# A change to a kernel

A Trainium2 kernel in raw Bass. Each change is traced through the code before it is run; then its result is given, and at the end why.

## The inputs

The reference program's inputs, by name, type and shape:

~~~text
L0_attn_x: float32 [4, 512, 128]
L0_attn_Wq: float32 [128, 128]
L0_attn_Wk: float32 [128, 128]
L0_attn_Wv: float32 [128, 128]
L0_attn_Wo: float32 [128, 128]
L0_ffn_gate_w: float32 [8, 128]
L0_ffn_gate_bias: float32 [8]
L0_ffn_w1: float32 [8, 256, 128]
L0_ffn_w2: float32 [8, 128, 256]
L0_ffn_w3: float32 [8, 256, 128]
L0_ffn_sw1: float32 [256, 128]
L0_ffn_sw2: float32 [128, 256]
L0_ffn_sw3: float32 [256, 128]
L0_c: float32 [4, 128]
L0_wmod: float32 [128, 768]
L1_attn_ln_g: float32 [128]
L1_attn_ln_b: float32 [128]
L1_attn_Wq: float32 [128, 128]
L1_attn_bq: float32 [128]
L1_attn_Wk: float32 [128, 128]
L1_attn_bk: float32 [128]
L1_attn_Wv: float32 [128, 128]
L1_attn_bv: float32 [128]
L1_attn_Wp: float32 [128, 128]
L1_attn_Wo: float32 [128, 128]
L1_attn_bo: float32 [128]
L1_attn_u_bias: float32 [16, 8]
L1_attn_v_bias: float32 [16, 8]
L1_ffn_router_w: float32 [64, 128]
L1_ffn_correction_bias: float32 [64]
L1_ffn_up_w: float32 [64, 128, 64]
L1_ffn_down_w: float32 [64, 64, 128]
L1_ffn_shared_up_w: float32 [128, 256]
L1_ffn_shared_down_w: float32 [256, 128]
L1_c: float32 [4, 128]
L1_wmod: float32 [128, 768]
~~~

## The kernel

This version passes the check below. Parts that the changes do not touch are left out, as marked.

~~~python
from collections import namedtuple
from contextlib import ExitStack
import numpy as np
import concourse.bass as bass
from concourse import mybir
P = 128
F32 = mybir.dt.float32
F32R = mybir.dt.float32r
BF16 = mybir.dt.bfloat16
U32 = mybir.dt.uint32
ALU = mybir.AluOpType
ACT = mybir.ActivationFunctionType
AX_X = mybir.AxisListType.X
B, T, D = 4, 512, 128
NTOK = B * T
# ... lines 16 to 24 left out
class Cfg:
    def __init__(self, rel):
        self.rel = rel
        self.scale = float(DH) ** -0.5
        self.E = 64 if rel else 8
        self.up = 1 if rel else 2
        self.units = 32 if rel else 16
def wait_past(eng, sem, value):
    if isinstance(value, int) and value <= 0:
        return
    eng.wait_ge(sem, value)
def add_layernorm(nc, name, src, dst, mul, add, centre, mean_w, ident, eps, counts, dst_hi=None, dst_lo=None, wt=None, wt_out=None, wt_view=lambda ap: ap, wt_bias=None):
    with ExitStack() as ctx:
        sb = lambda n, s, d=F32: ctx.enter_context(nc.sbuf_tensor(f"{name}_{n}", s, d))
        cent_ps = ctx.enter_context(nc.psum_tensor(f"{name}_cent", [P, B, T], F32))
        rstd_ps = ctx.enter_context(nc.psum_tensor(f"{name}_rstd", [P, B, T], F32))
        sq, scaled, norm = (sb(n, [P, B, T]) for n in ("sq", "scaled", "norm"))
        std, rstd = sb("std", [P, B, NB]), sb("rstd_sb", [P, B, NB])
        names = ("centered", "squared", "var_ready", "std_ready", "scaled", "rstd_ready", "rstd_spread", "norm_ready", "out_ready")
        names += (("hi_ready", "lo_ready") if dst_hi is not None else ()) + (("wt_ready",) if wt is not None else ())
        sem, base = {}, {}
        for n in names:
            sem[n], base[n] = counts.setdefault(n, (None, 0))
            if sem[n] is None:
                sem[n] = nc.alloc_semaphore(f"ln_{n}")
# ... lines 50 to 58 left out
        def _(pe):
            def center(b):
                pe.matmul(cent_ps[:, b, :], centre, src[:, tokens(b)], start=True, stop=True).then_inc(sem["centered"], 1)
            def variance(b):
                wait(pe, "squared", b + 1)
                for t in range(NB):
                    mm = pe.matmul(rstd_ps[:, b, t:t + 1], sq[:, b, t * P:(t + 1) * P], mean_w, start=True, stop=True, skip_group_check=True)
                mm.then_inc(sem["var_ready"], 1)
            def spread(b):
                wait(pe, "rstd_ready", b + 1)
                for t in range(NB):
                    mm = pe.matmul(rstd_ps[:, b, t * P:(t + 1) * P], rstd[:, b, t:t + 1].broadcast_to([P, P]), ident, start=True, stop=True, skip_group_check=True)
                mm.then_inc(sem["rstd_spread"], 1)
            def project(b):
                wait(pe, "out_ready", b + 1)
                for t in range(NB):
                    lo = b * T + t * P
                    mm = pe.matmul(wt_ps(b)[:, t, :], dst[:, lo:lo + P], wt, start=True, stop=True, skip_group_check=True)
# ... lines 77 to 91 left out
        def _(act):
# ... lines 93 to 95 left out
            def root(b):
                wait(act, "var_ready", b + 1)
                act.activation(std[:, b, :], rstd_ps[:, b, 0:NB], ACT.Sqrt, bias=eps[:, 0:1]).then_inc(sem["std_ready"], 1)
            def shift(b):
                wait(act, "norm_ready", b + 1)
                act.activation(dst[:, tokens(b)], norm[:, b, :], ACT.Identity, bias=add(b), scale=1.0).then_inc(sem["out_ready"], 1)
# ... lines 102 to 110 left out
        def _(ve):
# ... lines 112 to 114 left out
            def scale(b):
                wait(ve, "squared", b + 1)
                ve.tensor_scalar(scaled[:, b, :], cent_ps[:, b, :], mul(b), None, ALU.mult).then_inc(sem["scaled"], 1)
            def high(b):
                wait(ve, "out_ready", b + 1)
                ve.tensor_copy(dst_hi[:, tokens(b)], dst[:, tokens(b)]).then_inc(sem["hi_ready"], 1)
# ... lines 121 to 128 left out
            for b in range(B):
# ... lines 130 to 133 left out
                wait(ve, "scaled", b + 1)
                ve.tensor_tensor(norm[:, b, :], scaled[:, b, :], rstd_ps[:, b, :], ALU.mult).then_inc(sem["norm_ready"], 1)
                if dst_hi is not None and b > 0:
                    high(b - 1)
                if wt is not None and b > 1:
                    read_product(b - 2)
            if dst_hi is not None:
                high(B - 1)
# ... lines 142 to 145 left out
        def _(pool):
            if dst_lo is not None:
                for b in range(B):
                    wait(pool, "hi_ready", b + 1)
                    pool.tensor_tensor(dst_lo[:, tokens(b)], dst[:, tokens(b)], dst_hi[:, tokens(b)].bitcast(F32), ALU.subtract).then_inc(sem["lo_ready"], 1)
def add_modulation(nc, layers, start_sync, start_vector, start_gpsimd):
    with ExitStack() as ctx:
        sem = lambda n: nc.alloc_semaphore(f"mod_{n}")
        loaded, silu_ready, made, copied, step = sem("ld"), sem("silu"), sem("mm"), sem("cp"), sem("step")
        tiles = []
        for k, (cT, wmod, mod) in enumerate(layers):
            tiles.append((
                ctx.enter_context(nc.sbuf_tensor(f"mod_c{k}", [P, B], F32)),
                ctx.enter_context(nc.sbuf_tensor(f"mod_s{k}", [P, B], F32)),
                ctx.enter_context(nc.sbuf_tensor(f"mod_w{k}", [P, 6 * D], F32)),
                ctx.enter_context(nc.sbuf_tensor(f"mod_sg{k}", [P, 2, B], F32)),
                ctx.enter_context(nc.sbuf_tensor(f"mod_mg{k}", [P, 2, B], F32)),
                ctx.enter_context(nc.psum_tensor(f"mod_p{k}", [P, 6, B], F32)),
# ... lines 164 to 167 left out
        def _(sp):
            for (cT, wmod, _), t in zip(layers, tiles):
                sp.dma_start(t[0][:], cT).then_inc(loaded, 16)
                sp.dma_start(t[2][:], wmod).then_inc(loaded, 16)
            start_sync(sp)
# ... lines 173 to 188 left out
        def _(ve):
            start_vector(ve)
            for k, ((_, _, mod), t) in enumerate(zip(layers, tiles)):
                ve.wait_ge(made, k + 1)
                ve.tensor_copy(mod[:], t[5][:]).then_inc(copied, 1)
                ve.wait_ge(copied, k + 1)
                sg, mg = t[3], t[4]
                gates = mod[:, 2::3, :]
                gains = mod[:, 1::3, :]
                ve.tensor_scalar(sg[:], gates, 0.0, 2.0, ALU.is_ge, ALU.mult).then_inc(step, 1)
                ve.tensor_scalar(mg[:], gates, -1.0, None, ALU.mult).then_inc(step, 1)
# ... lines 200 to 203 left out
                ve.scalar_tensor_tensor(out=gates, in0=sg[:], scalar=-1.0, in1=mg[:], op0=ALU.add, op1=ALU.mult).then_inc(step, 1)
def add_attention(nc, cfg, xT, hT, vall, qz, diag, wp_all, wp_all_loaded, gate, consts, dram):
    rel = cfg.rel
    name = "rel" if rel else "cau"
    with ExitStack() as ctx:
        sb = lambda n, s, d=F32: ctx.enter_context(nc.sbuf_tensor(f"{name}_{n}", s, d))
        sem = lambda n: nc.alloc_semaphore(f"{name}_{n}")
        ps = ctx.enter_context(nc.psum_tensor(f"{name}_ps", [P, 8, T], F32))
        S = lambda i: ps[:, i, :]
        BANK_A, BANK_B, BANK_T = ps[:, 4, :], ps[:, 5, :], lambda j: ps[:, 6 + j % 2, :]
# ... lines 214 to 255 left out
        if rel:
            with nc.Block() as setup:
                @setup.sync
                def _(sp):
                    sp.dma_start(cols[:], dram["cols"]).then_inc(once, 16)
# ... lines 261 to 264 left out
                def _(ve):
                    ve.wait_ge(wp_all_loaded, 16)
                    for g in range(NG):
# ... lines 268 to 271 left out
                        ve.scalar_tensor_tensor(out=wp_all[:, g, :], in0=wp_hi[:].bitcast(F32), scalar=consts["neg_lo_k"],
                                                in1=raw, op0=ALU.mult, op1=ALU.add).then_inc(wp_split, 1)
# ... lines 274 to 276 left out
                    ve.tensor_scalar(gbo[:], gate, cols[:, 4, 0:1], None, ALU.mult).then_inc(bias_step, 1)
                    ve.tensor_copy(bks[:], cols[:, 3, :])
                    ve.wait_ge(bias_step, 3)
                    ve.tensor_scalar(bqu[:], rot1[:, 0:NG], cfg.scale, None, ALU.mult)
                    ve.tensor_scalar(bqv[:], rot2[:, 0:NG], cfg.scale, None, ALU.mult)
                    for b in range(B):
                        s = slice(b * T, (b + 1) * T)
                        ve.tensor_scalar(xT[:, s], xT[:, s], gbo[:, b:b + 1], None, ALU.add)
        block = ctx.enter_context(nc.Block())
        def loop(eng, body):
            def two(m):
                for p in range(2):
                    body(2 * m + p, p, isinstance(m, int) and 2 * m + p == NIT - 1)
# ... lines 290 to 299 left out
        def _(sp):
            def load_wqk(n):
                wait_past(sp, proj_ready, 2 * n)
                sp.dma_start(wqk[:], dram["wqk"][bass.ds(n % NG, 1)].rearrange("o p (k m) -> p (o k) m", k=2)).then_inc(wqk_loaded, 16)
            def load_wp(n):
                wait_past(sp, g_ready, HG * n)
                sp.dma_start(wp[:].bitcast(F32), wp_all[:, bass.ds(n % NG, 1), :].bitcast(F32).rearrange(
                    "p o (h k m) -> p (o h) k m", h=HG, k=2)).then_inc(wp_loaded, 16)
            def place_queries(n, p):
                sp.wait_ge(q_stacked, n + 1)
                for h in range(HG):
                    r = slice(h * QW, (h + 1) * QW)
                    sp.dma_start(qz[p][r, h, :].bitcast(F32), qst[r, :].bitcast(F32)).then_inc(placed[p], 16)
            def body(n, p, last):
                wait_past(sp, pv_ready, n)
                sp.dma_start(vcur[:], vall[:, bass.ds((n // NG) * NB, NB), bass.ds((n % NG) * HG, HG), :]).then_inc(v_loaded, 16)
                if not (isinstance(n, int) and n + 2 >= NIT):
                    load_wqk(n + 2)
                if not rel and not last:
                    place_queries(n + 1, 1 - p)
                wait_past(sp, wo_done, n)
                sp.dma_start(wo[:], dram["wo"][bass.ds(n % NG, 1)].rearrange("o p m -> p (o m)")).then_inc(wo_loaded, 16)
                if rel and not last:
# ... lines 323 to 329 left out
            loop(sp, body)
        @block.tensor
        def _(pe):
            def project(n):
                pe.wait_ge(wqk_loaded, 16 * (n + 1))
                wait_past(pe, q_scaled, NPROJ * n)
                if rel and not (isinstance(n, int) and n == 0):
# ... lines 337 to 339 left out
                batch = hT[:, bass.ds((n // NG) * T, T)]
# ... lines 341 to 350 left out
            def diagonal(n, h, i, last=False):
                if i == 0:
                    pe.wait_ge(g_summed, HG * n + h + 1)
                    if h == 2 and not last:
# ... lines 355 to 358 left out
                bank, g = ps[:, 4 + i % 2, :], gT[:, h % 2, :]
                pe.matmul(bank[:, 0:w], g[:, d:d + P], consts["pe"][:, T + d:T + d + w], start=True, stop=True,
                          skip_group_check=True)
                pe.matmul(bank[:, DIAG:DIAG + w], g[:, d + 1:d + P + 1], consts["pe"][:, d:d + w], start=True, stop=True,
                          skip_group_check=True).then_inc(lu_ready, 1)
            def scores(n, p, h, i):
# ... lines 365 to 370 left out
                q, k = qz[p][:, h, d:e], kst[p]
                if not rel:
                    w = max(e, 2 * P)
                    pe.matmul(S(i)[:, 0:w], q, k[:, 0:w], start=True, stop=False, skip_group_check=True)
                    pe.matmul(S(i)[:, d:e], consts["ident_bf"], consts["causal"], start=False, stop=True,
                              skip_group_check=True).then_inc(scores_ready, 1)
                    return
                g = gT[:, h % 2, :]
                mm = pe.matmul(S(i), q, k[:], start=True, stop=False, skip_group_check=True)
                if i > 0:
                    mm = pe.matmul(S(i)[:, 0:d], g[:, d:e], consts["pe"][:, T:T + d], start=False, stop=False, skip_group_check=True)
                if i < NB - 1:
                    mm = pe.matmul(S(i)[:, e + 1:T], g[:, d + 1:e + 1], consts["pe"][:, e + 1:T], start=False, stop=False,
                                   skip_group_check=True)
                mm.then_inc(scores_ready, 1)
            def transposes(n, h, j):
# ... lines 387 to 391 left out
                for i in range(0 if rel else j, NB):
                    tr = pe.transpose(BANK_T(j)[:, i * P:(i + 1) * P], probs[:, h % 2, i, j * P:(j + 1) * P], consts["ident"])
                tr.then_inc(turned, 1)
            def values(n, last=False):
# ... lines 396 to 398 left out
                if not rel and not last:
# ... lines 400 to 403 left out
                for j in range(NB):
                    i0 = 0 if rel else j * P
                    for h in range(HG):
                        mm = pe.matmul(BANK_O[h * QW:(h + 1) * QW, i0:T], vcur[:, j, h, :], pT[:, h, j, i0:T],
                                       start=(j == 0), stop=(j == NB - 1), skip_group_check=True)
                mm.then_inc(pv_ready, 1)
            def sums(n):
                pe.wait_ge(o_copied, n + 1)
                for i in range(NB):
                    mm = pe.matmul(BANK_R[:, i * HG:(i + 1) * HG], o_sb[:, i * P:(i + 1) * P], consts["pick"],
                                   start=True, stop=True, skip_group_check=True)
                mm.then_inc(sums_ready, 1)
            def spread_recips(n):
                pe.wait_ge(recip_spread, n + 1)
                for i in range(NB):
                    mm = pe.matmul(BANK_R[:, i * P:(i + 1) * P], spread[:, i * HG:(i + 1) * HG, :].rearrange("p h q -> p (h q)"),
                                   consts["ident"], start=True, stop=True, skip_group_check=True)
# ... lines 421 to 425 left out
            def body(n, p, last):
                first = isinstance(n, int) and n == 0
                for h in range(HG):
                    before = (n - 1, HG - 1) if h == 0 else (n, h - 1)
                    after = (n + 1, 0) if h == HG - 1 else (n, h + 1)
                    turn = h > 0 or not first
                    tail = not first and h == 1
                    if rel:
                        diagonal(n, h, 0, last)
                        diagonal(n, h, 1)
                        scores(n, p, h, 0)
                        if tail:
                            values(n - 1, last)
# ... lines 439 to 445 left out
                        if not (h == HG - 1 and last):
# ... lines 447 to 452 left out
                        if h == 1 and not last:
# ... lines 454 to 460 left out
                    else:
                        for j in range(NB):
                            if turn:
                                transposes(*before, j)
                            if j % 2 and not (h == HG - 1 and last):
                                for i in (j - 1, j):
                                    scores(after[0], 1 - p if h == HG - 1 else p, after[1], i)
                        if h == 0:
                            if not last:
                                project(n + 1)
                            if not first:
                                values(n - 1, last)
                        elif not first:
# ... lines 474 to 488 left out
        def _(act):
            def read(dst, bank, bias, scale):
                if bias is None:
                    ins = act.activation(dst[:], bank, ACT.Copy, scale=scale)
                else:
                    ins = act.activation(dst[:], bank, ACT.Identity, bias=bias, scale=scale)
                ins.then_inc(q_scaled, 1)
            def read_projections(n):
# ... lines 497 to 500 left out
                if rel:
                    wait_past(act, a_stacked, n)
                    read(as_, BANK_A, bqv[:, bass.ds(g, 1)], cfg.scale)
                read(qs, BANK_A, bqu[:, bass.ds(g, 1)] if rel else None, cfg.scale)
                act.wait_ge(proj_ready, 2 * n + 2)
                read(ks, BANK_B, bks[:, bass.ds(g, 1)] if rel else None, 1.0)
            def exp(n, h, i):
# ... lines 508 to 512 left out
                act.activation(probs[:, h % 2, i, 0:w], S(i)[:, 0:w], ACT.Exp, bias=negmax[:, h, i:i + 1],
                               scale=-1.0 if rel else 1.0).then_inc(exp_ready, 1)
            def copy(n, h, j):
                if h == 0 and j == ACT_COPIES[0]:
                    wait_past(act, pv_ready, n)
                i0 = 0 if rel else j * P
                act.wait_ge(turned, HG * NB * n + NB * h + j + 1)
                act.copy(pT[:, h, j, i0:T], BANK_T(j)[:, i0:T]).then_inc(copied_by_act, 1)
            def copy_values(n):
                act.wait_ge(pv_ready, n + 1)
                wait_past(act, o_normed, n)
                act.copy(o_sb[:], BANK_O).then_inc(o_copied, 1)
            def body(n, p, last):
                first = isinstance(n, int) and n == 0
                for h in range(HG):
                    before = (n - 1, HG - 1) if h == 0 else (n, h - 1)
                    turn = h > 0 or not first
# ... lines 530 to 532 left out
                    for i in range(NB):
                        if rel and i == 3 and h == 1 and not last:
                            read_projections(n + 1)
                        exp(n, h, i)
                        if h == 1 and i == (0 if rel else 2) and not first:
                            copy_values(n - 1)
                        for j in after_exp.get(i, ()):
                            if turn and j in ACT_COPIES:
                                copy(*before, j)
                    if not rel and h == 0 and not last:
# ... lines 543 to 545 left out
            for j in ACT_COPIES:
                copy(NIT - 1, HG - 1, j)
            copy_values(NIT - 1)
        @block.vector
        def _(ve):
            def stack_queries(n, p):
# ... lines 552 to 554 left out
                ve.scalar_tensor_tensor(out=qst[:], in0=q_hi[:].bitcast(F32), scalar=consts["neg_lo_q"],
                                        in1=qs[:], op0=ALU.mult, op1=ALU.add).then_inc(q_stacked, 1)
            def stack_keys(n, p):
                ve.wait_ge(rounded, NPROJ * (n + 1))
                wait_past(ve, scores_ready, HG * NB * (n - 1))
                ve.scalar_tensor_tensor(out=kst[p][:], in0=k_hi[:].bitcast(F32), scalar=consts["neg_lo_k"],
                                        in1=ks[:], op0=ALU.mult, op1=ALU.add).then_inc(k_stacked, 1)
            def stack_positions(n):
                ve.wait_ge(rounded, NPROJ * n + 1)
                wait_past(ve, g_ready, HG * n)
                ve.scalar_tensor_tensor(out=ast[:], in0=a_hi[:].bitcast(F32), scalar=consts["neg_lo_q"],
                                        in1=as_[:], op0=ALU.mult, op1=ALU.add).then_inc(a_stacked, 1)
            def copy(n, h, j):
                wait_past(ve, pv_ready, n)
                i0 = 0 if rel else j * P
                ve.wait_ge(turned, HG * NB * n + NB * h + j + 1)
                ve.tensor_copy(pT[:, h, j, i0:T], BANK_T(j)[:, i0:T]).then_inc(copied_by_dve, 1)
            def rotate(n, h):
                ve.wait_ge(g_ready, HG * n + h + 1)
                wait_past(ve, g_summed, HG * n + h)
                ve.tensor_tensor(rot1[:], BANK_A, consts["cos"], ALU.mult).then_inc(rotated, 1)
                ve.tensor_tensor(rot2[:], BANK_B, consts["sin"], ALU.mult).then_inc(rotated, 1)
            def mask(n, h, i):
                base = HG * NB * n + NB * h
                w = min(DIAG, T - i * P)
                d, bank = slice(i * P, i * P + w), ps[:, 4 + i % 2, :]
                ve.wait_ge(lu_ready, base + i + 1)
                wait_past(ve, max_ready, base + i + 1 - NB)
                ve.tensor_tensor(diag[:, i, d], bank[:, 0:w], consts["lower"][:, 0:w], ALU.mult).then_inc(lower_masked, 1)
                ve.wait_ge(lower_masked, base + i + 1)
                ve.sem_inc(ve_passed, 1)
                ve.copy_predicated(diag[:, i, d], consts["upper"][:, 0:w], bank[:, DIAG:DIAG + w]).then_inc(diag_masked, 1)
            def maximum(n, h, i):
# ... lines 588 to 591 left out
                if rel:
                    ve.wait_ge(diag_masked, base + i + 1)
                    ve.sem_inc(ve_passed, 1)
# ... lines 595 to 604 left out
            def normalise(n):
                ve.wait_ge(spread_ready, n + 1)
                wait_past(ve, wo_done, n)
                ve.tensor_tensor(o_norm[:], o_sb[:], BANK_R, ALU.mult).then_inc(o_normed, 1)
            def add_to_x(n):
                ve.wait_ge(wo_done, n + 1)
                wait_past(ve, x_added, n)
                s = bass.ds((n // NG) * T, T)
                ve.scalar_tensor_tensor(out=xT[:, s], in0=BANK_O, scalar=gate[:, bass.ds(n // NG, 1)],
                                        in1=xT[:, s], op0=ALU.mult, op1=ALU.add).then_inc(x_added, 1)
            def body(n, p, last):
                first = isinstance(n, int) and n == 0
                for h in range(HG):
                    before = (n - 1, HG - 1) if h == 0 else (n, h - 1)
                    after = (n + 1, 0) if h == HG - 1 else (n, h + 1)
                    tail = not first and h == 1
                    stack = not last
                    if rel:
# ... lines 623 to 626 left out
                        mask(n, h, 3)
                        maximum(n, h, 1)
                        if tail:
                            reciprocals(n - 1)
                        if not (h == HG - 1 and last):
                            rotate(*after)
                        maximum(n, h, 2)
                        if tail:
                            normalise(n - 1)
                        maximum(n, h, 3)
                        if tail:
                            add_to_x(n - 1)
                        if stack and h == 2:
                            stack_positions(n + 1)
                            stack_queries(n + 1, 1 - p)
                        if stack and h == 3:
                            stack_keys(n + 1, 1 - p)
                    else:
                        if h > 0 or not first:
                            copy(*before, 1)
                        if h == 0 and not (isinstance(n, int) and n < 2):
                            add_to_x(n - 2)
                        if stack and h == 1:
# ... lines 650 to 662 stand in the diff
            stack_keys(0, 0)
            if rel:
                rotate(0, 0)
            else:
                for i in range(NB):
                    maximum(0, 0, i)
            loop(ve, body)
            for j in DVE_COPIES:
                copy(NIT - 1, HG - 1, j)
            if not rel:
                add_to_x(NIT - 2)
            reciprocals(NIT - 1)
            normalise(NIT - 1)
            add_to_x(NIT - 1)
        @block.gpsimd
        def _(pool):
            def high(n, k, dst, src):
                pool.wait_ge(q_scaled, NPROJ * n + k + 1)
                wait_past(pool, k_stacked if k == NPROJ - 1 else q_stacked, n)
                if rel and k == 0:
                    wait_past(pool, a_stacked, n)
                pool.sem_inc(pool_passed, 1)
                pool.tensor_copy(dst[:], src[:]).then_inc(rounded, 1)
            def high_queries(n):
                if rel:
                    high(n, 0, a_hi, as_)
                high(n, NPROJ - 2, q_hi, qs)
            def high_keys(n):
                high(n, NPROJ - 1, k_hi, ks)
# ... lines 692 to 695 left out
            def body(n, p, last):
                for h in range(HG):
                    if rel and not (h == HG - 1 and last):
                        sum_rotated(*((n + 1, 0) if h == HG - 1 else (n, h + 1)))
                    if h == (1 if rel else 0) and not last:
                        high_queries(n + 1)
                    if h == (2 if rel else 0) and not last:
# ... lines 703 to 708 left out
Router = namedtuple("Router", "load zero turn activate copy_turned choose ready")
def make_router(nc, ctx, cfg, logits, CT, turned_bank, consts, dram):
    E, NT, name = cfg.E, NTOK // P, "r1" if cfg.rel else "r0"
    G, GE = 8, 8
    BIG = 3e38
    sb = lambda n, s, d=F32: ctx.enter_context(nc.sbuf_tensor(f"{name}_{n}", s, d))
    sem = lambda n: nc.alloc_semaphore(f"{name}_{n}")
    bias = sb("bias", [P, E])
# ... lines 717 to 719 left out
    stack = sb("stack", [P, NT, P], F32R)
    if cfg.rel:
# ... lines 722 to 727 left out
    loaded, act_ready, step = sem("ld"), sem("act"), sem("st")
# ... lines 729 to 731 left out
    def load(sp):
        sp.dma_start(bias[:], dram["bias"]).then_inc(loaded, 16)
    def zero(pool):
        pool.memset(stack[:].bitcast(F32), 0.0).then_inc(in_ready, 1)
        if cfg.rel:
            pool.memset(masked[:], 0.0).then_inc(in_ready, 1)
    def turn(pe):
        pe.wait_ge(stacked, 2)
        for t in range(NT):
            if t % NB == 0:
                wait_past(pe, ready, t // NB - 1)
            tr = pe.transpose(turned_bank(t // NB)[:, (t % NB) * P:(t % NB + 1) * P], stack[:, t, :].bitcast(F32), consts["ident"])
            if t % NB == NB - 1:
                tr.then_inc(turned, 1)
    def activate(act):
        if cfg.rel:
            act.activation(score[:], logits[:], ACT.Sigmoid).then_inc(act_ready, 1)
        else:
            act.wait_ge(step, 2)
            act.activation(rep[:], biased[:], ACT.Exp).then_inc(act_ready, 1)
    def copy_turned(act):
        for b in range(B):
            act.wait_ge(turned, b + 1)
            act.copy(CT[:, b * T:(b + 1) * T], turned_bank(b)).then_inc(ready, 1)
    def choose(ve):
# ... lines 757 to 762 left out
        ve.wait_ge(in_ready, 1 + cfg.rel)
        if not cfg.rel:
            chain(ve.tensor_reduce(red[:], logits[:], AX_X, ALU.max))
            chain(ve.tensor_tensor(biased[:], logits[:], over_experts(red[:]), ALU.subtract))
            ve.wait_ge(act_ready, 1)
            chain(ve.reduce_sum(red[:], rep[:], AX_X))
            chain(ve.reciprocal(rcp[:], red[:]))
            chain(ve.tensor_tensor(score[:], rep[:], over_experts(rcp[:]), ALU.mult))
        else:
            ve.wait_ge(act_ready, 1)
        bias_all = bias[:].unsqueeze(1).broadcast_to([P, NT, E])
# ... lines 774 to 783 left out
        if not cfg.rel:
            pick_top(rep[:], biased[:], 2)
            chain(ve.scalar_tensor_tensor(out=comb[:], in0=rep[:], scalar=-1e38, in1=score[:], op0=ALU.is_le, op1=ALU.mult))
        else:
# ... lines 788 to 794 left out
            w, hi, lo, hi_next, lo_next = 4, hi1, lo1, hi2, lo2
            while w > 1:
                ha, hb = pairs(hi[:, :, 0:w], w // 2)
                la, lb = pairs(lo[:, :, 0:w], w // 2)
                u = w // 2
                chain(ve.tensor_tensor(t1[:, :, 0:u], ha, hb, ALU.min))
                chain(ve.tensor_tensor(t2[:, :, 0:u], la, lb, ALU.max))
                chain(ve.tensor_tensor(lo_next[:, :, 0:u], t1[:, :, 0:u], t2[:, :, 0:u], ALU.max))
                chain(ve.tensor_tensor(hi_next[:, :, 0:u], ha, hb, ALU.max))
                w, hi, lo, hi_next, lo_next = u, hi_next, lo_next, hi, lo
            chain(ve.tensor_tensor(gs[:].rearrange("p t g -> p (t g)"), hi[:, :, 0], lo[:, :, 0], ALU.add))
            pick_top(grep[:], gs[:], 4)
            chain(ve.tensor_scalar(gmask[:], grep[:], -1e38, None, ALU.is_le))
            chain(ve.tensor_copy(emask[:], gmask[:].rearrange("p t g -> p (t g)").unsqueeze(2).broadcast_to([P, NT * G, GE])))
            chain(ve.copy_predicated(masked[:].rearrange("p t (g e) -> p (t g) e", e=GE), emask[:], v))
            pick_top(rep[:], masked[:], 8)
            chain(ve.scalar_tensor_tensor(out=sel[:], in0=rep[:], scalar=-1e38, in1=score[:], op0=ALU.is_le, op1=ALU.mult))
            chain(ve.reduce_sum(red[:], sel[:], AX_X))
            chain(ve.tensor_scalar(red[:], red[:], 1e-20, None, ALU.add))
            chain(ve.reciprocal(rcp[:], red[:]))
            chain(ve.tensor_scalar(rcp[:], rcp[:], 2.5, None, ALU.mult))
            chain(ve.tensor_tensor(comb[:], sel[:], over_experts(rcp[:]), ALU.mult))
        ve.tensor_copy(stack[:, :, 0:E], comb[:]).then_inc(stacked, 1)
# ... lines 818 to 824 stand in the diff
    SEL, DOWN = up, up + 1
    NSH = 2 * B
    with ExitStack() as ctx:
        sb = lambda n, s, d=F32: ctx.enter_context(nc.sbuf_tensor(f"{name}_{n}", s, d))
# ... lines 829 to 848 stand in the diff
            body(0, False)
            if after_shared:
                after_shared(eng)
            with eng.Fori(1, STEPS - 1) as k:
                body(k, False)
            body(STEPS - 1, True)
        @block.sync
        def _(sp):
            def body(k, last):
# ... lines 858 to 872 stand in the diff
                pe.matmul(bank, w_hi[q][:, a, :], h_lo[:, tok], start=False, stop=False)
                return pe.matmul(bank, w_lo[q][:, a, :], h_hi[:, tok], start=False, stop=True)
            def body(k, last):
                shared = isinstance(k, int) and k == 0
                for q in range(2):
                    u = 2 * k + q
                    for b in range(B):
                        m = B * u + b
                        tok = slice(b * T, (b + 1) * T)
                        if b == 0:
                            pe.wait_ge(w_split, u + 1)
                        wait_past(pe, act_ready, m - 1)
                        project(A(b), q, 0, tok).then_inc(up_ready, 1)
                        if up == 2:
                            wait_past(pe, gated, m)
                            project(Bk, q, 1, tok).then_inc(up2_ready, 1)
                        if not shared:
                            if up == 1:
                                pe.wait_ge(scaled_ready, m - 1)
                            else:
                                pe.wait_ge(hidden_ready, m)
# ... lines 894 to 903 stand in the diff
                router.turn(pe)
                pe.wait_ge(router.ready, B)
# ... lines 906 to 911 stand in the diff
                        m = B * (2 * k + q) + b
# ... lines 913 to 961 stand in the diff
                ve.scalar_tensor_tensor(out=xT[:, s], in0=ps[:, b, :], scalar=gate[:, b:b + 1], in1=xT[:, s],
                                        op0=ALU.mult, op1=ALU.add).then_inc(added, 1)
        @block.gpsimd
        def _(pool):
            router.zero(pool)
            if up == 2:
                return
            def body(k, last):
                shared = isinstance(k, int) and k == 0
# ... lines 971 to 977 stand in the diff
                            pool.wait_ge(scaled_ready, m + 1)
                        pool.tensor_tensor(hidden[:, b, :], acts[:, b, :], other[:, b, :], ALU.mult).then_inc(hidden_ready, 1)
            steps(pool, body)
N_CONST = 3 * P + HG + 2 * DIAG + 4 * T + 2
def build_program(nc, a, out, upto=99):
    with ExitStack() as ctx:
        sb = lambda n, s, d=F32: ctx.enter_context(nc.sbuf_tensor(n, s, d))
        xT, hT = sb("xT", [P, NTOK]), sb("hT", [P, NTOK])
        const = sb("const", [P, N_CONST])
        bf = sb("const_bf", [P, 2, P], BF16)
        mods = [sb(f"mod{k}", [P, 6, B]) for k in range(2)]
        mean_w, eps_col = sb("mean_w", [P, 1]), sb("eps", [P, 1])
        gate_w = [sb("gate0", [P, 8]), sb("gate1", [P, 64])]
        wv, gb, bv = [sb(f"wv{k}", [P, D]) for k in range(2)], sb("ln_gb", [P, 2]), sb("bv", [P, D])
        load_done, wp_loaded, out_done = (nc.alloc_semaphore(n) for n in ("load_done", "wp_loaded", "out_done"))
        vall = sb("vall", [P, B * NB, H, QW])
        qz = [sb(f"qz{p}", [P, HG, T], F32R) for p in range(2)]
        diag = sb("diag", [P, NB, T])
        wp_all = sb("wp_all", [P, NG, HG * 2 * P], F32R)
        consts, at = {}, 0
        for key, n in (("ident", P), ("causal_f", P), ("pick", HG), ("lower", DIAG), ("upper_f", DIAG), ("pe", 2 * T), ("cos", T), ("sin", T),
                       ("neg_lo_q", 1), ("neg_lo_k", 1), ("centre", P)):
            consts[key] = const[:, at:at + n]
            at += n
        upper = sb("upper", [P, DIAG], U32)
        consts["upper"] = upper[:]
        consts["ident_bf"], consts["causal"] = bf[:, 0, :], bf[:, 1, :]
        def start_sync(sp):
            for dst, src in ((xT[:], a["xT"]), (const[:, 0:at], a["const"]), (wv[0][:], a["wv0"]), (wv[1][:], a["wv1"]),
                             (gb[:], a["ln_gb"]), (bv[:], a["bv"]), (gate_w[0][:], a["gate0"]), (gate_w[1][:], a["gate1"])):
                sp.dma_start(dst, src).then_inc(load_done, 16)
            sp.wait_ge(load_done, 128)
            sp.dma_start(wp_all[:].bitcast(F32), a["wp1"].rearrange("g p m -> p g m")).then_inc(wp_loaded, 16)
        def start_vector(ve):
# ... lines 1012 to 1014 left out
            ve.tensor_copy(bf[:, 0, :], consts["ident"])
            ve.tensor_copy(bf[:, 1, :], consts["causal_f"])
            ve.tensor_copy(upper[:], consts["upper_f"])
        def start_gpsimd(pool):
            pool.memset(vall[:, :, :, 0:DH + 1], 1.0)
            pool.memset(vall[:, :, :, DH + 1:QW], 0.0)
            for q in qz:
                pool.memset(q[:].bitcast(F32), 0.0)
            pool.memset(diag[:], 0.0)
        counts = {}
        add_modulation(nc, [(a["c0"], a["wmod0"], mods[0]), (a["c1"], a["wmod1"], mods[1])], start_sync, start_vector, start_gpsimd)
        for k, cfg in enumerate((Cfg(False), Cfg(True))):
            mod = mods[k]
            shift = lambda j, mod=mod: (lambda b: mod[:, j, b:b + 1])
            if upto < 4 * k + 1:
                break
            ln = (consts["centre"], mean_w[:], consts["ident"], eps_col, counts)
            v_out = lambda b: vall[:, b * NB:(b + 1) * NB, :, 0:DH]
            by_head = lambda ap: ap.rearrange("p t (h d) -> p t h d", d=DH)
            if cfg.rel:
                add_layernorm(nc, f"ln{k}m", xT, hT, shift(1), shift(0), *ln)
                add_layernorm(nc, f"ln{k}a", hT, hT, lambda b: gb[:, 0:1], lambda b: gb[:, 1:2], *ln, wt=wv[k][:], wt_out=v_out,
                              wt_view=by_head, wt_bias=by_head(bv[:].unsqueeze(1).broadcast_to([P, NB, D])))
            else:
                add_layernorm(nc, f"ln{k}a", xT, hT, shift(1), shift(0), *ln, wt=wv[k][:], wt_out=v_out, wt_view=by_head)
            if upto < 4 * k + 2:
                break
            add_attention(nc, cfg, xT, hT, vall, qz, diag, wp_all, wp_loaded, mod[:, 2, :], consts,
                          {n: a.get(f"{n}{k}") for n in ("wqk", "wo", "cols")})
            if upto < 4 * k + 3:
                break
            with nc.sbuf_tensor(f"hhi{k}", [P, NTOK], F32R) as h_hi, nc.sbuf_tensor(f"hlo{k}", [P, NTOK], F32R) as h_lo, \
                    nc.sbuf_tensor(f"CT{k}", [P, NTOK], F32R) as CT:
# ... lines 1048 to 1054 stand in the diff
                res = hT if upto in (1, 5) else xT
                sp.dma_start(out, res[:]).then_inc(out_done, 16)
                sp.wait_ge(out_done, 16)
def constants():
    ident = np.eye(P)
    i, j = np.arange(P)[:, None], np.arange(P)[None, :]
    causal = np.where(j > i, NEG, 0.0)
    pick = (i == j[:, :HG] * QW + DH).astype(float)
    jd = np.arange(DIAG)[None, :]
    tri = np.concatenate([(jd <= i), (jd >= i + 2)], 1).astype(float)
    div = np.exp(np.arange(0, D, 2, dtype=np.float32) * np.float32(-np.log(10000.0) / D)).astype(np.float64)
    w = np.repeat(div, 2)[:, None]
    odd = (np.arange(D) % 2)[:, None]
    x = np.concatenate([np.arange(T), T + np.arange(T)])[None, :]
    pe = np.where(odd == 1, np.cos(w * x), np.sin(w * x))
    r = np.arange(1, T + 1)[None, :]
    cos, sin = np.cos(w * r), np.sin(w * r) * np.where(odd == 1, -1.0, 1.0)
    row = np.arange(P)[:, None] % QW // DH
    return np.concatenate([ident, causal, pick, tri, pe, cos, sin, -1.0 * (row == 1), -1.0 * (row == 2), ident - 1.0 / D], 1).astype(np.float32)
def stacked_columns(w):
    w = w.reshape(w.shape[0], NG, HG, 1, DH)
    z = np.zeros_like(w)
    return np.concatenate([w, w, w, z], 3).reshape(w.shape[0], NG, P).transpose(1, 0, 2)
def selectors(units, up):
    s = np.zeros((units + 2, P, P), np.float32)
    for u in range(units):
        for m in range(P):
            e = u // 2 if up == 2 else 2 * u + m // 64
            s[u + 2, e, m] = s[u + 2, 64 + e, m] = 1.0
    return s
def pack_units(ups, sel, down):
    return np.ascontiguousarray(np.concatenate([*ups, sel, down], 2))
def lay_out(d):
    f = {k: np.asarray(v) for k, v in d.items()}
    a = {"xT": f["L0_attn_x"].reshape(NTOK, D).T, "const": constants(), "ln_gb": np.stack([f["L1_attn_ln_g"], f["L1_attn_ln_b"]], 1)}
# ... lines 1090 to 1099 left out
    both = np.stack([stacked_columns(wp), stacked_columns(swapped)])
# ... lines 1101 to 1106 left out
    a["cols1"] = np.stack([col(f[p + "bq"]), col(f[p + "u_bias"]), col(f[p + "v_bias"]), col(f[p + "bk"]),
# ... lines 1108 to 1112 left out
    halves = lambda shared, w: np.concatenate([shared[None], w]).reshape(-1, P, D)
# ... lines 1114 to 1116 left out
    up = f["L1_ffn_up_w"].reshape(32, 2, D, 64).transpose(0, 2, 1, 3).reshape(32, D, P)
    sup = f["L1_ffn_shared_up_w"].reshape(D, 2, P).transpose(1, 0, 2)
    down = f["L1_ffn_down_w"].reshape(32, P, D)
    sdown = f["L1_ffn_shared_down_w"].reshape(2, P, D)
    a["units1"] = pack_units([np.concatenate([sup, up])], selectors(32, 1), np.concatenate([sdown, down]))
# ... lines 1122 to 1132 left out
~~~

## The check

Each version is built for the chip and then run in the instruction-level simulator with its race detector on. The run must end, and the outputs must be finite and agree with the reference within bounds. A version can fail by a data race, a semaphore race, a deadlock, NaN or inf, wrong values, a read of memory that it has not written, or a refusal by the build. The simulator fills memory that was never written with NaN and refuses most reads of bytes that still belong to an earlier tile.

## Change 1, to the kernel above

~~~diff
--- before.py
+++ after.py
@@ -650,13 +650,13 @@
                             stack_queries(n + 1, 1 - p)
                         if h == 2 and not first:
                             reciprocals(n - 1)
-                        if stack and h == 2:
-                            stack_keys(n + 1, 1 - p)
                         if h == 3 and not first:
                             normalise(n - 1)
                         if not (h == HG - 1 and last):
                             for i in range(NB):
                                 maximum(*after, i)
+                        if stack and h == 2:
+                            stack_keys(n + 1, 1 - p)
             if rel:
                 stack_positions(0)
             stack_queries(0, 0)
@@ -818,7 +818,7 @@
         ve.wait_ge(stacked, 1)
         ve.tensor_tensor(stack[:, :, 64:64 + E], comb[:], stack[:, :, 0:E].bitcast(F32), ALU.subtract).then_inc(stacked, 1)
     return Router(load=load, zero=zero, turn=turn, activate=activate, copy_turned=copy_turned, choose=choose, ready=ready)
-def add_moe(nc, cfg, xT, h_hi, h_lo, logits, CT, gate, consts, dram):
+def add_moe(nc, cfg, xT, hT, qz, h_hi, h_lo, logits, CT, gate, consts, dram):
     up, name = cfg.up, "m1" if cfg.rel else "m0"
     U = cfg.units + 2
     STEPS = U // 2
@@ -829,20 +829,27 @@
         sem = lambda n: nc.alloc_semaphore(f"{name}_{n}")
         ps = ctx.enter_context(nc.psum_tensor(f"{name}_ps", [P, 8, T], F32))
         w = [sb(f"w{q}", [P, up + 2, P]) for q in range(2)]
-        w_hi = [sb(f"whi{q}", [P, up + 1, P], F32R) for q in range(2)]
-        w_lo = [sb(f"wlo{q}", [P, up, P], F32R) for q in range(2)]
+        w_hi = [sb(f"whi{q}", [P, up + 2, P], F32R) for q in range(2)]
+        w_lo = [sb(f"wlo{q}", [P, up + 1, P], F32R) for q in range(2)]
         acts = sb("acts", [P, B, T])
         scaled = sb("scaled", [P, B, T])
-        hidden = sb("hidden", [P, B, T])
+        hidden = hT[:].rearrange("p (b t) -> p b t", b=B)
+        if cfg.rel:
+            hidden_hi, hidden_lo = qz
+        else:
+            hidden_hi, hidden_lo = (sb(n, [P, B, T], F32R) for n in ("hidhi", "hidlo"))
         w_loaded = [sem("wl0"), sem("wl1")]
         w_rounded, w_split = sem("wr"), sem("ws")
+        down_rounded, down_split = sem("dr"), sem("ds")
         up_ready, up2_ready, comb_ready, act_ready = sem("up"), sem("up2"), sem("cb"), sem("act")
+        hi_ready, lo_ready = sem("hh"), sem("hl")
         gated = sem("gt")
         scaled_ready, hidden_ready, down_done, added = sem("sc"), sem("hid"), sem("dn"), sem("add")
         A = lambda m: ps[:, 4 + m % 2, :]
         Bk = ps[:, 6, :]
         C = lambda m: ps[:, 6 + m % 2, :] if up == 1 else ps[:, 7, :]
-        LAG = 2
+        LAG = 4 if up == 1 else 3
+        SPLIT_AT = 1
         router = make_router(nc, ctx, cfg, logits, CT, lambda b: ps[:, 6 + b % 2, :], consts, dram)
         block = ctx.enter_context(nc.Block())
         def steps(eng, body, after_shared=None):
@@ -858,15 +865,20 @@
                 for q in range(2):
                     u = 2 * k + q
                     wait_past(sp, w_loaded[q], 16 * k)
-                    wait_past(sp, down_done, B * u - B)
+                    wait_past(sp, down_split, u - 1)
                     sp.dma_start(w[q][:], dram["units"][bass.ds(u, 1)].rearrange("o p (k m) -> p (o k) m", k=up + 2)).then_inc(w_loaded[q], 16)
             router.load(sp)
             steps(sp, body)
         @block.tensor
         def _(pe):
-            def down(m, q, b, first):
-                pe.wait_ge(hidden_ready, m + 1)
-                pe.matmul(ps[:, b, :], w[q][:, DOWN, :], hidden[:, b, :], start=first, stop=False,
+            def down(m, u_down, q, b, first):
+                pe.wait_ge(lo_ready, m + 1)
+                if b == 0:
+                    pe.wait_ge(down_split, u_down + 1)
+                y = ps[:, b, :]
+                pe.matmul(y, w_hi[q][:, DOWN, :], hidden_hi[:, b, :], start=first, stop=False, skip_group_check=True)
+                pe.matmul(y, w_hi[q][:, DOWN, :], hidden_lo[:, b, :], start=False, stop=False, skip_group_check=True)
+                pe.matmul(y, w_lo[q][:, up, :], hidden_hi[:, b, :], start=False, stop=False,
                           skip_group_check=True).then_inc(down_done, 1)
             def project(bank, q, a, tok):
                 pe.matmul(bank, w_hi[q][:, a, :], h_hi[:, tok], start=True, stop=False)
@@ -894,10 +906,10 @@
                             pe.matmul(C(b), w_hi[q][:, SEL, :], CT[:, tok], start=True, stop=True).then_inc(comb_ready, 1)
                         if not (shared and m < LAG):
                             old = (b - LAG) % B
-                            down(m - LAG, q if b >= LAG else 1 - q, old, first=shared and m - LAG < B)
+                            down(m - LAG, u - (b < LAG), q if b >= LAG else 1 - q, old, first=shared and m - LAG < B)
                 if last:
                     for b in range(B - LAG, B):
-                        down(B * U - B + b, 1, b, False)
+                        down(B * U - B + b, U - 1, 1, b, False)
             def turn_weights(pe):
                 if up == 2:
                     pe.wait_ge(gated, NSH)
@@ -906,6 +918,10 @@
             steps(pe, body, turn_weights)
         @block.scalar
         def _(act):
+            def high(m, b):
+                act.wait_ge(hidden_ready, m + 1)
+                wait_past(act, down_done, m + 1 - B)
+                act.copy(hidden_hi[:, b, :], hidden[:, b, :]).then_inc(hi_ready, 1)
             def body(k, last):
                 for q in range(2):
                     for b in range(B):
@@ -913,49 +929,69 @@
                         act.wait_ge(up_ready, m + 1)
                         wait_past(act, hidden_ready, m + 1 - B)
                         act.activation(acts[:, b, :], A(b), ACT.Relu if up == 1 else ACT.Silu).then_inc(act_ready, 1)
-            router.activate(act)
+                        if not (isinstance(m, int) and m == 0):
+                            high(m - 1, (b - 1) % B)
             steps(act, body, router.copy_turned)
+            high(B * U - 1, B - 1)
         def split(ve, u, k, q):
             ve.wait_ge(w_loaded[q], 16 * (k + 1))
             wait_past(ve, hidden_ready, B * (u - 1))
-            ve.tensor_copy(w_hi[q][:], w[q][:, 0:up + 1, :]).then_inc(w_rounded, 1)
+            ve.tensor_copy(w_hi[q][:, 0:DOWN, :], w[q][:, 0:DOWN, :]).then_inc(w_rounded, 1)
             ve.wait_ge(w_rounded, u + 1)
-            ve.tensor_tensor(w_lo[q][:], w[q][:, 0:up, :], w_hi[q][:, 0:up, :].bitcast(F32), ALU.subtract).then_inc(w_split, 1)
+            ve.tensor_tensor(w_lo[q][:, 0:up, :], w[q][:, 0:up, :], w_hi[q][:, 0:up, :].bitcast(F32), ALU.subtract).then_inc(w_split, 1)
+        def split_down(ve, u, q):
+            ve.wait_ge(w_split, u + 1)
+            wait_past(ve, down_done, B * (u - 1))
+            ve.tensor_copy(w_hi[q][:, DOWN, :], w[q][:, DOWN, :]).then_inc(down_rounded, 1)
+            ve.wait_ge(down_rounded, u + 1)
+            ve.tensor_tensor(w_lo[q][:, up, :], w[q][:, DOWN, :], w_hi[q][:, DOWN, :].bitcast(F32), ALU.subtract).then_inc(down_split, 1)
         @block.vector
         def _(ve):
             split(ve, 0, 0, 0)
+            split_down(ve, 0, 0)
             split(ve, 1, 0, 1)
             router.choose(ve)
+            def low(m, b):
+                ve.wait_ge(hi_ready, m + 1)
+                wait_past(ve, down_done, m + 1 - B)
+                ve.tensor_tensor(hidden_lo[:, b, :], hidden[:, b, :], hidden_hi[:, b, :].bitcast(F32), ALU.subtract).then_inc(lo_ready, 1)
+            def gate_tile(m, b, shared):
+                ve.wait_ge(act_ready, m + 1)
+                ve.wait_ge(up2_ready, m + 1)
+                if shared:
+                    ve.tensor_tensor(hidden[:, b, :], Bk, acts[:, b, :], ALU.mult).then_inc(gated, 1)
+                    ve.wait_ge(gated, m + 1)
+                    ve.sem_inc(hidden_ready, 1)
+                    return
+                ve.tensor_tensor(scaled[:, b, :], Bk, acts[:, b, :], ALU.mult).then_inc(gated, 1)
+                ve.wait_ge(comb_ready, m + 1 - NSH)
+                ve.wait_ge(gated, m + 1)
+                ve.tensor_tensor(hidden[:, b, :], C(b), scaled[:, b, :], ALU.mult).then_inc(hidden_ready, 1)
+            def scale_tile(m, b):
+                ve.wait_ge(act_ready, m + 1)
+                ve.wait_ge(comb_ready, m + 1 - NSH)
+                ve.wait_ge(hidden_ready, m + 1 - B)
+                ve.tensor_tensor(scaled[:, b, :], C(b), acts[:, b, :], ALU.mult).then_inc(scaled_ready, 1)
             def body(k, last):
                 shared = isinstance(k, int) and k == 0
                 for q in range(2):
                     u = 2 * k + q
                     for b in range(B):
                         m = B * u + b
-                        if b == 3 and not (last and q == 1) and not (shared and q == 0):
-                            split(ve, u + 1, k + q, 1 - q)
                         if up == 2:
-                            ve.wait_ge(act_ready, m + 1)
-                            ve.wait_ge(up2_ready, m + 1)
-                            if shared:
-                                wait_past(ve, down_done, m + 1 - B)
-                                ve.tensor_tensor(hidden[:, b, :], Bk, acts[:, b, :], ALU.mult).then_inc(gated, 1)
-                                ve.wait_ge(gated, m + 1)
-                                ve.sem_inc(hidden_ready, 1)
-                                continue
-                            ve.tensor_tensor(scaled[:, b, :], Bk, acts[:, b, :], ALU.mult).then_inc(gated, 1)
-                            ve.wait_ge(comb_ready, m + 1 - NSH)
-                            ve.wait_ge(gated, m + 1)
-                            ve.wait_ge(down_done, m + 1 - B)
-                            ve.tensor_tensor(hidden[:, b, :], C(b), scaled[:, b, :], ALU.mult).then_inc(hidden_ready, 1)
+                            gate_tile(m, b, shared)
                         elif shared:
                             ve.sem_inc(scaled_ready, 1)
                         else:
-                            ve.wait_ge(act_ready, m + 1)
-                            ve.wait_ge(comb_ready, m + 1 - NSH)
-                            ve.wait_ge(hidden_ready, m + 1 - B)
-                            ve.tensor_tensor(scaled[:, b, :], C(b), acts[:, b, :], ALU.mult).then_inc(scaled_ready, 1)
+                            scale_tile(m, b)
+                        if not (shared and m == 0):
+                            low(m - 1, (b - 1) % B)
+                        if b == SPLIT_AT and not (last and q == 1) and not (shared and q == 0):
+                            split(ve, u + 1, k + q, 1 - q)
+                        if b == SPLIT_AT + 1 and not (last and q == 1):
+                            split_down(ve, u + 1, 1 - q)
             steps(ve, body)
+            low(B * U - 1, B - 1)
             for b in range(B):
                 ve.wait_ge(down_done, B * (U - 1) + b + 1)
                 s = slice(b * T, (b + 1) * T)
@@ -971,7 +1007,7 @@
                 for q in range(2):
                     for b in range(B):
                         m = B * (2 * k + q) + b
-                        wait_past(pool, down_done, m + 1 - B)
+                        wait_past(pool, lo_ready, m + 1 - B)
                         pool.wait_ge(act_ready, m + 1)
                         other = acts if shared else scaled
                         if not shared:
@@ -1048,7 +1084,7 @@
                 with nc.sbuf_tensor(f"logits{k}", [P, B * NB, cfg.E], F32) as logits:
                     add_layernorm(nc, f"ln{k}f", xT, hT, shift(4), shift(3), *ln, dst_hi=h_hi, dst_lo=h_lo, wt=gate_w[k][:],
                                   wt_out=lambda b, logits=logits: logits[:, b * NB:(b + 1) * NB, :])
-                    add_moe(nc, cfg, xT, h_hi, h_lo, logits, CT, mod[:, 5, :], consts, {"units": a[f"units{k}"], "bias": a[f"bias{k}"]})
+                    add_moe(nc, cfg, xT, hT, qz, h_hi, h_lo, logits, CT, mod[:, 5, :], consts, {"units": a[f"units{k}"], "bias": a[f"bias{k}"]})
         with nc.Block() as block:
             @block.sync
             def _(sp):
~~~

### Trace

1. Hunks in order.
   - Causal attention: `stack_keys(n + 1, 1 - p)` moves from before `normalise` to after the `maximum` loop of h == 2. It touches `kst`, `k_stacked`.
   - `add_moe` signature: gains `hT`, `qz`.
   - Setup: `w_hi` grows to up + 2 rows and `w_lo` to up + 1. `hidden` becomes a view of `hT`. `hidden_hi`/`hidden_lo` are `qz` or new tensors. Four semaphores are added, and LAG becomes 4 or 3.
   - Sync: the load of `w[q]` waits on `down_split`.
   - PE: `down` becomes three matmuls into bank b, with waits on `lo_ready` and `down_split`.
   - ACT: `high` is added inside the loop and after it, and `router.activate(act)` is a minus line.
   - DVE: `split` is cut, `split_down`, `low`, `gate_tile` and `scale_tile` are added, and splits move to b == 1 and b == 2.
   - Pool: waits on `lo_ready`. The call site passes `hT, qz`.

2. Does the moved `stack_keys` starve anything? At h == 2, `after` is (n, 3), whose scores use the keys of n. Keys of n + 1 are first needed by `scores(n + 1, 1 - p, 0, i)`, whose maxima DVE takes at h == 3, later in program order. The overwrite of `kst[1 - p]` waits `scores_ready >= HG * NB * n`, so every score of n - 1 is finished. The move holds up.

3. Are the new operands legal and big enough? `hT` is [128, 2048], viewed as 4 by 512. `qz[p]` is [P, HG, T] F32R, the shape `hidden_hi[:, b, :]` needs. DOWN = up + 1 fits `w_hi`, and index up fits `w_lo`. Each down matmul writes 512 fp32, one bank. Layer 1's attention is over before `qz` is reused, and `hT` has already been read by the layernorm that produces `h_hi`, `h_lo` and the logits. Layer 0 grows by about 10 KiB; the total cannot be formed from the printed lines.

4. Does the down schedule cover every tile? With LAG 4, m = 4 gives `down(0, 0, 1, 0, first=True)` for u = 1, q = 1, so buffer 1 - q = 0, as unit 0 requires. The tail is b = 0..3 of unit U - 1. With LAG 3, m = 3 gives `down(0, 0, 0, 0, True)`; m = 4 gives tile 1 on buffer 0. The tail is b = 1..3. `first` holds for tiles 0..3 only, and the other two matmuls of each tile have `start=False`, so they add. Coverage is exact.

5. Can `split_down` at b == 2 lock with PE? For unit u + 1 it waits `down_done >= 4u` at m = 4u + 2.
   - up == 2: tile 4u - 1 is issued at PE's m = 4u + 2, which needs gated and hidden_ready >= 4u + 2 and lo_ready >= 4u. DVE has already passed those.
   - up == 1: it is issued at m = 4u + 3, needing act_ready and scaled_ready >= 4u + 2 and lo_ready >= 4u. All are available too.
   So there is no cycle here.

6. Is the weight buffer reload safe? SP waits `down_split >= u - 1`, meaning unit u - 2 is fully split. `split_down` itself waits `w_split` and `down_rounded`, so all reads of that `w[q]` precede the reload. Overwriting the DOWN row waits for all four downs of the unit two back.

7. Is `hidden` overwritten too early when up == 2, now that DVE's `down_done` wait is gone? `gate_tile(m)` waits `act_ready >= m + 1`. ACT got there through `up_ready >= m + 1`, and PE issued that project after `down(m - 4)`, which waited `lo_ready >= m - 3`. Both earlier readers of that slot are therefore finished. For up == 1, Pool waits `lo_ready >= m - 3` directly.

8. Who now carries the waits attached to the removed `router.activate(act)`? The router's `activate` holds the printed increments of the router's own `act_ready`: `act.activation(score[:], logits[:], ACT.Sigmoid).then_inc(act_ready, 1)` for rel, and `act.activation(rep[:], biased[:], ACT.Exp).then_inc(act_ready, 1)` otherwise. This semaphore is `sem("act")` under the r0 or r1 name, separate from the MoE's `act_ready`.
   Was the call moved? The plus lines of the scalar block are `high`, its call in `body`, and `high(B * U - 1, B - 1)` after `steps`. None calls `activate`. The one line between the two hunks is `m = B * (2 * k + q) + b`. The printed body of `steps` calls only `body` and `after_shared`, and ACT passes `router.copy_turned`, which copies transposes and touches `ready`.
   The hunk offsets agree: 906 maps to 918, and four added lines take 913 to 929, so no line is inserted unseen.

9. What does layer 0 do then? DVE runs `split(0)`, `split_down(0)` (its `down_done` wait is skipped at -4), `split(1)`, then `router.choose(ve)`. In `choose` with `cfg.rel` false, it does the maximum and `biased`, then `ve.wait_ge(act_ready, 1)`. The value stays 0, so DVE never leaves `choose` and never enters its `body`.

10. How do the others stop? ACT finishes the activation of m = 0, then at m = 1 performs that tile's activation and calls `high(0, 0)`, which waits `hidden_ready >= 1`. In layer 0 only DVE's `gate_tile` increments it. PE projects m = 0, then its second projection at m = 1 waits `gated >= 1`, also DVE's. SP waits on `down_split`, which stands at 1 and needs 2 for unit 3. Every engine with work left is waiting, and nothing outstanding can raise these semaphores. Lines 757 to 762 of `choose` are left out, but they run on DVE and precede a wait that needs the missing ACT result.

11. Weighing: the restructured splitting, lag and buffer reuse stand up in the order found above. The lost `router.activate` call is certain on every schedule and is met in layer 0's MoE block, before any tile is gated. No race or bad value was found ahead of it, and `rep` is not read before the blocked wait. The forecast is a hang, with DVE waiting on the router's `act_ready`.

Verdict before the run: it deadlocks (chance of passing: 3 in 100).

### Result

The version deadlocked.

~~~text
DeadlockException: Deadlock detected!
simulate(): machine quiescent with 52 timeline(s) still parked — deadlock:
  core 0 I-2966: parked on SemWait { wait: SyncWait { sync_type: semaphore, id: 159, ant_name: Some("m0_gt"), wait_mode: sem_ge_imm, wait_value: Some(1), wait_reg: None }, receive_overhead_ns: 29 }
  core 0 I-3349: parked on SemWait { wait: SyncWait { sync_type: semaphore, id: 161, ant_name: Some("m0_hid"), wait_mode: sem_ge_imm, wait_value: Some(1), wait_reg: None }, receive_overhead_ns:
~~~

## Trying a fix

Steps 8 to 10 found it: with `router.activate(act)` gone, DVE parks on the router's `act_ready` in `choose`. The message fits: `m0_gt` at 1 is PE's wait at m = 1, `m0_hid` at 1 is ACT's `high(0, 0)`. It is cut before any router wait shows.

~~~diff
--- before.py
+++ after.py
@@ -932,4 +932,5 @@
                         if not (isinstance(m, int) and m == 0):
                             high(m - 1, (b - 1) % B)
+            router.activate(act)
             steps(act, body, router.copy_turned)
             high(B * U - 1, B - 1)
~~~

ACT again gives the router its one increment before the loop. Layer 0's `step` wait of 2 needs only DVE's first two chained operations, so no cycle arises. `choose` can finish, then `gate_tile` or `scale_tile` runs. Recounting `high`, `low`, both splits and the lagged downs finds each awaited tile already reachable. What remains is the unproven part after the hang: layer 1's reuse of `qz`, accuracy and left-out lines. The build already accepted the layout. Chance of passing: 88 in 100.

The patched version passed the check.

The run confirms that the restored call ends the hang and that nothing behind it fails the check; the patched version was not run on a chip. It cures the fault, adds no order beyond what the passing kernel had, and gives up no part of the change. In layer 0 the call has to come before `high(0, 0)` in the first pass of the body, since that waits on DVE, which is still in `choose`. That `step` needs "only DVE's first two chained operations" rests on `chain`, which is left out, so it is likely.

## Why change 1 failed

A wait whose only increment is gone cannot be met; the rule comes from the code. Before the change, ACT ran `router.activate(act)` ahead of its loop, so the producer came before everything that depended on it. A chip would hang too (not run): the Trainium skill's page on debugging hangs lists unsatisfiable semaphore waits as a cause.

The trace in hindsight. The forecast of a deadlock was right, by the real cause. Steps 8 to 10 decided it.

Step 4 is false in one call: "`down(0, 0, 1, 0, first=True)`". With u = 1, q = 1, b = 0 and LAG 4, the third argument is `1 - q` = 0, as the same sentence then says.

Step 8 rests on printed lines, and its hunk offsets recount correctly; step 10 marks the left-out lines 757 to 762. The patched version keeps the moved `stack_keys`, the splits, the reuse of `hT` and `qz`, and both values of LAG, so its pass supports in the simulator what steps 2, 3, 5, 6 and 7 say of them. LAG 4 in layer 1, which the failing run never reached, ran there too.

To carry over. When a rewrite of an engine's block drops a helper call, list the semaphores that the helper increments and find an increment that can still be reached for each wait on them that remains; a like-named semaphore, here the MoE's own `act_ready`, does not count.
